# A change to a kernel

A Trainium2 kernel in raw Bass. Each change is traced through the code before it is run; then its result is given, and at the end why.

## The inputs

The reference program's inputs, by name, type and shape:

~~~text
L0_attn_x: float32 [8, 1024, 128]
L0_attn_qkv_w: float32 [128, 384]
L0_attn_qkv_b: float32 [384]
L0_attn_gate_w: float32 [128, 128]
L0_attn_gate_b: float32 [128]
L0_attn_ln_g: float32 [128]
L0_attn_ln_b: float32 [128]
L0_ffn_router_w: float32 [8, 128]
L0_ffn_router_b: float32 [8]
L0_ffn_temperature: float32 [1]
L0_ffn_wg: float32 [8, 128, 256]
L0_ffn_wp: float32 [8, 128, 256]
L0_ffn_wo: float32 [8, 256, 128]
~~~

## The kernel

This version passes the check below. Parts that the changes do not touch are left out, as marked.

~~~python
from contextlib import ExitStack
import concourse.bass as bass
from concourse import mybir
F32 = mybir.dt.float32
F32R = mybir.dt.float32r
BF16 = mybir.dt.bfloat16
I32 = mybir.dt.int32
U32 = mybir.dt.uint32
ALU = mybir.AluOpType
ACT = mybir.ActivationFunctionType
AX_X = mybir.AxisListType.X
LN_EPS = 1e-5
# ... lines 13 to 17 left out
def sparse_block_kernel(nc, x, qkv_w, qkv_b, gate_w, gate_b, ln_g, ln_b,
                        router_w, router_b, temperature, wg, wp, wo, out):
    P = nc.NUM_PARTITIONS
    B, T, D = x.shape
    E, _, FF = wg.shape
    C = T // P
    NT = B * C
    G = 4
    GW = G * P
    NG = NT // G
# ... lines 28 to 34 left out
    NBLOCK = NT // 2 + K - 1
    PAIRS = (NT - K + 1) // 2
    SINGLES = NT + K - 1 - 2 * PAIRS
    NE = PAIRS + SINGLES
    NB = 10
# ... lines 40 to 44 left out
    BASE, Z = slice(0, D), slice(D, 2 * D)
    GATE_UP, TOKEN, GATE_LOW, SLOT_UP = range(2 * D, 2 * D + 4)
    ROW_UP, ROW = 2 * D + 2, 2 * D + 4
# ... lines 48 to 67 left out
    with ExitStack() as ctx:
# ... lines 69 to 72 left out
        def steps(names):
            return [sem(name) for name in names.split()]
        rows = sb("rows", [P, NT, ROW])
        with ExitStack() as late:
            def last_use(name, shape, dt=F32):
                return late.enter_context(nc.sbuf_tensor(name, shape, dt))
            with nc.sbuf_tensor("w_plain", [P, 2, 4 * FF], F32) as w_plain:
# ... lines 80 to 89 left out
        ones = sb("ones", [P, P])
# ... lines 91 to 112 left out
        minus_one = sb("minus_one", [P, 1])
# ... lines 114 to 116 left out
        with nc.sbuf_tensor("w_first", [P, E * W_EXPERT - NT * LV], F32), nc.sbuf_tensor("lv", [P, NT, LV], F32) as lv:
# ... lines 118 to 129 left out
        r1p = sb("r1p", [P, NT])
        base_off = sb("base_off", [P, NT])
# ... lines 132 to 175 left out
        before_h = sb("before_h", [P, P], BF16)
# ... lines 177 to 204 left out
        need = sb("need", [1, PAIRS])
        need_first = sb("need_first", [1, PAIRS])
        need_no = sb("need_no", [1, PAIRS], I32)
        with ExitStack() as early:
            def first(name, shape, dt=F32):
                return early.enter_context(nc.sbuf_tensor(name, shape, dt))
            th = first("th", [P, GW])
            kg = first("kg", [P, GW])
# ... lines 213 to 218 stand in the diff
            scores = first("scores", [P, 2, G, P])
            state = first("state", [P, C, D1])
            den = first("den", [P, G])
            rden = first("rden", [P, G])
        xT_low = sb("xT_low", [P, 2, W], F32R)
        relu = sb("relu", [P, 2, FB * W])
        hT = sb("hT", [P, 3, FB, W])
        w_whole = sb("w_whole", [P, E, 2 * FF])
        psum = ctx.enter_context(nc.psum_tensor("psum", [P, 8, 512], F32))
        x_in = [sem(f"x_in{b}") for b in range(B)]
        (v_loaded, w_loaded, const_ready, lower_cleared, upper_cleared, scattered_soon, scattered_late, arrived) = steps(
# ... lines 230 to 237 stand in the diff
        (route_dve, route_act, route_pe) = steps("route_dve route_act route_pe")
        (projections_rounded, projections_divided, z_rounded, z_divided) = steps(
            "projections_rounded projections_divided z_rounded z_divided")
        (g_ready, k_ready, q_ready, th_done, kg_done, ek_done, eq_done, kp_done, qp_done) = steps(
            "g_ready k_ready q_ready th_done kg_done ek_done eq_done kp_done qp_done")
        (a_ready, a_masked, kt_ready, kt_saved, s_ready, s_saved, o_ready, den_step, row_done,
         o_chunk, chunk_step) = steps(
            "a_ready a_masked kt_ready kt_saved s_ready s_saved o_ready den_step row_done "
            "o_chunk chunk_step")
        (whole_loaded, w_rounded, w_divided, class_counted, pack_ready, gate_step, gates_summed, gates_inverted) = steps(
            "whole_loaded w_rounded w_divided class_counted pack_ready gate_step gates_summed gates_inverted")
        row_in = [sem(f"row_in{q}") for q in range(NB)]
        row_out = [sem(f"row_out{q}") for q in range(NB)]
        (row_turned, xT_rounded, xT_ready, w_copied, g_up, u_up, relu_done, h_done, wo_done,
         y_saved, landed) = steps(
            "row_turned xT_rounded xT_ready w_copied g_up u_up relu_done h_done wo_done y_saved landed")
# ... lines 254 to 259 stand in the diff
        SPLIT_AFTER = {3: 0, 4: 1, 6: 2, 8: 3, 10: 4, 13: 5}
        assert all(n > FREED_BY[e] for n, e in SPLIT_AFTER.items()) and FREED_BY[E - 1] == NG - 1
        BLOCKS = [(0, C), (C, 2 * C)] + [(t0, t0 + 2 * C) for t0 in range(2 * C, NT, 2 * C)]
        block_of = {t // G: k for k, block in enumerate(BLOCKS) for t in range(*block)}
        ACT_Z, DVE_Z, POOL_Z = (0, 1, 3, 5, 8, 11, 13), (6, 14), (2, 4, 7, 9, 10, 12, 15)
        ACT_ZT, DVE_ZT = (0, 1, 2, 3, 4, 6, 7, 8, 9, 14, 13, 12), (5, 11, 10, 15)
        ACT_LV, DVE_LV = (0, 1, 2, 3, 5, 7, 8, 9, 10, 13, 12, 14, 15), (4, 6, 11)
        TURN_ORDER = (0, 1, 2, 3, 4, 5, 6, 7, 8, 9, 11, 10, 14, 13, 12, 15)
        TURN_BANKS = ((0, 3, 6, 9, 14, 15), (1, 4, 7, 11, 13), (2, 5, 8, 10, 12))
        LV_BANKS = ((0, 2, 4, 6, 8, 11, 13, 14), (1, 3, 5, 7, 9, 10, 12, 15))
        turn_bank = {g: 4 + at for at, line in enumerate(TURN_BANKS) for g in line}
# ... lines 271 to 273 left out
        assert all(sorted(sum(lines, ())) == list(range(NG)) for lines in (
            (ACT_Z, DVE_Z, POOL_Z), (ACT_ZT, DVE_ZT), (ACT_LV, DVE_LV), TURN_BANKS, LV_BANKS))
# ... lines 276 to 287 left out
        ROUTE_BANK = 2
# ... lines 289 to 292 left out
        PLACES = [(0, ROUTE_BANK), (1, 4)]
# ... lines 294 to 299 left out
        def bank_q(n):
            return 1 if n <= EARLY else 2
# ... lines 302 to 310 left out
        def pack_reader(engine):
            packs = {}
            def expert(a, i):
                at = listed(a * NE + i)
                k = a * NPACK + at // PACK
                if k not in packs:
                    _, (packs[k],) = nc.values_load_multi_w_load_instructions(
                        packed_no[:, k:k + 1], engines=[engine], min_val=0, max_val=E ** PACK - 1, bass_reorder=False,
                        skip_runtime_bounds_check_because="eight class numbers below 8 in base 8")
# ... lines 320 to 323 left out
        def _(sp):
            for b in range(B):
                sp.dma_start(rows[:, b * C:(b + 1) * C, BASE], x_view[b]).then_inc(x_in[b], 16)
# ... lines 327 to 337 left out
            def load_row(n, source, columns):
# ... lines 339 to 341 left out
                first = sp.value_load(row_tile[:, n // NE, listed(n):listed(n) + 1], min_val=0, max_val=2 * NBLOCK)
                if n == 0:
                    sp.wait_ge(q_ready, NG - 1)
# ... lines 345 to 352 left out
                sp.dma_start(row[:, q, 0:tiles, 0:columns],
                             source.rearrange("(t p) r -> p t r", p=P)[:, bass.ds(first, tiles), :]).then_inc(row_in[q], 16)
            for e in range(1, E - 1):
                sp.wait_ge(o_ready, FREED_BY[e] + 1)
# ... lines 357 to 370 left out
        def _(pool):
            pool.memset(ones[:], 1.0).then_inc(const_ready, 1)
            pool.memset(ident[:], 0.0).then_inc(const_ready, 1)
            pool.memset(minus[:], -1.0 / P).then_inc(const_ready, 1)
            pool.memset(minus_one[:], -1.0).then_inc(const_ready, 1)
# ... lines 376 to 378 left out
            pool.memset(before_h[:], 1.0).then_inc(const_ready, 1)
# ... lines 380 to 385 left out
            count_up(rows[:, :, TOKEN].bitcast(U32), [[P, NT]], 0, 1)
# ... lines 387 to 393 left out
            pool.affine_select(out=before_h[:], in_=before_h[:], compare_op=ALU.is_ge, fill=0.0, base=-1,
# ... lines 395 to 403 left out
            pool.tensor_scalar(b_wide[:], ones[:], b_col[:], 1.0 / P, ALU.mult, ALU.mult)
# ... lines 405 to 409 left out
            def normalise(g):
                pool.wait_ge(scale_ready, block_of[g] + 1)
                for t in range(g * G, (g + 1) * G):
                    last = pool.tensor_scalar(rows[:, t, Z], rows[:, t, BASE], rs[:, 1, t:t + 1], z_off[:, t:t + 1],
                                              ALU.mult, ALU.add)
                last.then_inc(z_pool, 1)
# ... lines 416 to 443 left out
            pool.wait_ge(pack_ready, PACK + 5)
            for a in range(2):
                pool.affine_select(out=before_wide[:, a], in_=before_wide[:, a], compare_op=ALU.is_ge, fill=0.0,
                                   base=a * K - 1, pattern=[[1, K + 1]], channel_multiplier=-1).then_inc(pack_ready, 1)
            pool.wait_ge(pack_ready, PACK + 7)
            pool.memset(before_wide[0:K, 1], 0.0).then_inc(pack_ready, 1)
            pool.wait_ge(scale_ready, len(BLOCKS) + 1)
# ... lines 451 to 461 stand in the diff
                ins.then_inc(gate_step, 1)
                pool.wait_ge(gate_step, gates_done[0])
            pool.wait_ge(route_dve, RANKED_STEP)
            gate(pool.tensor_tensor(rC[:, :, 0:4], rC[:, :, 0:4], rC[:, :, 4:8], ALU.add))
            gate(pool.tensor_tensor(rC[:, :, 0:2], rC[:, :, 0:2], rC[:, :, 2:4], ALU.add))
            pool.tensor_tensor(first_low, is_low, top1, ALU.mult)
            pool.tensor_tensor(second_low, is_low, top2, ALU.mult)
# ... lines 469 to 471 left out
            pool.tensor_tensor(gate_scale, gate_scale, top2, ALU.add).then_inc(gates_summed, 1)
            pool.tensor_tensor(top2, top2, second_low, ALU.subtract)
            gate(pool.tensor_tensor(top1, top1, first_low, ALU.subtract))
            gate(pool.tensor_tensor(first_low, first_low, top2, ALU.add))
            pool.wait_ge(gates_inverted, 1)
            gate(pool.tensor_tensor(gate_scale, gate_scale, root2[:], ALU.mult))
            pool.tensor_tensor(second_low, second_low, top1, ALU.add)
# ... lines 479 to 484 stand in the diff
                for t in range(n * G, (n + 1) * G):
                    pool.wait_ge(row_done, t + 1)
                    pool.indirect_dma_start(by_lower, bass.IndirectOffsetOnAxis(ap=slot_u[:, t:t + 1], axis=0),
                                            rows[:, t, :], None)\
                        .then_inc(scattered_soon if t < SOON else scattered_late, 16)
                    if t == SOON:
                        pool.wait_ge(scattered_soon, 16 * SOON)
# ... lines 492 to 511 left out
            for n in range(NE, 2 * NE):
                q = n % NB
                for k in range(width(n)):
                    pool.wait_ge(y_saved, tiles_before(n) + k + 1)
                    pool.indirect_dma_start(out_rows, bass.IndirectOffsetOnAxis(
                        ap=row[:, q, k, TOKEN:TOKEN + 1].bitcast(U32), axis=0),
                        row[:, q, k, BASE], None, bounds_check=last_token, oob_is_err=False)\
# ... lines 519 to 522 left out
        def _(act):
# ... lines 524 to 530 left out
            def save_zT(g):
                act.wait_ge(zT_ready, TURN_ORDER.index(g) + 1)
                act.activation(zT[:, g * G:(g + 1) * G, :], psum[:, turn_bank[g], :].rearrange("p (g t) -> p g t", g=G),
                               ACT.Identity, bias=ones[:, 0:1]).then_inc(zT_act, 1)
            def root(k):
                t0, t1 = BLOCKS[k]
                act.wait_ge(var_ready, k + 1)
                act.activation(sq[:, :, t0:t1], va[:, :, t0:t1], ACT.Sqrt).then_inc(sqrt_out, 1)
            act.wait_ge(const_ready, NCONST)
            act.activation(rden[:, 0:1], ones[:, 0:1], ACT.Sqrt)
            def normalise(g):
                act.wait_ge(scale_ready, block_of[g] + 1)
                for t in range(g * G, (g + 1) * G):
                    last = act.activation(rows[:, t, Z], rows[:, t, BASE], ACT.Identity,
                                          bias=z_off[:, t:t + 1], scale=rs[:, 1, t:t + 1])
                last.then_inc(z_act, 1)
# ... lines 547 to 592 left out
            save_lv(14)
            save_lv(15)
            def tanh_gate(n):
                act.wait_ge(g_ready, n + 1)
                if n > 0:
                    act.wait_ge(kg_done, n)
                act.activation(th[:], psum[:, 0, :], ACT.Tanh, scale=0.5).then_inc(th_done, 1)
            def exp_query(n):
# ... lines 601 to 613 stand in the diff
                if n > 0:
                    act.wait_ge(s_ready, states_before(n))
                act.activation(ktok[:], psum[:, 3, :].rearrange("p (g t) -> p g t", g=G), ACT.Copy)\
                   .then_inc(kt_saved, 1)
            def save_state(n, c):
                b, cb = n // GB, G * (n % GB) + c
                if cb == C - 1:
                    return
                act.wait_ge(s_ready, (C - 1) * b + cb + 1)
                if b > 0:
                    act.wait_ge(o_ready, GB * (b - 1) + (1 if cb + 1 < G else 2))
                act.activation(state[:, cb + 1, :], psum[:, 5, 0:D1], ACT.Copy).then_inc(s_saved, 1)
            def round_expert(e):
                act.wait_ge(ew_loaded[e], 48)
                act.activation(w_split[:, e, HIGH], w_expert[:, e, LOW], ACT.Copy).then_inc(w_rounded, 1)
# ... lines 629 to 640 stand in the diff
            act.wait_ge(w_step, 6)
# ... lines 642 to 652 stand in the diff
            relu_key(2)
            save_kt(1)
            exp_query(2)
            tanh_gate(3)
# ... lines 657 to 666 stand in the diff
            save_state(2, 3)
            for n in range(EARLY, NG):
                ahead = n + 1 < NG
                if ahead:
                    tanh_gate(n + 1)
                save_kt(n)
                if SPLIT <= n + 2 < NG:
                    round_z(n + 2)
                save_state(n, 0)
                if ahead:
                    exp_query(n + 1)
                save_state(n, 1)
                if ahead:
                    exp_key(n + 1)
                save_state(n, 2)
                if ahead:
                    relu_key(n + 1)
                save_state(n, 3)
                if n in SPLIT_AFTER:
                    round_expert(SPLIT_AFTER[n])
                if n == NG - 2:
                    round_expert(E - 2)
            act.wait_ge(route_dve, TABLES_STEP)
            expert = pack_reader(mybir.EngineType.Activation)
            def copy_weights(n, number):
                if n >= 2:
                    act.wait_ge(u_up, n - 1)
                if width(n) == 1:
                    act.activation(w_plain[:, n % 2, 0:2 * FF], w_whole[:, bass.ds(number, 1), :].rearrange("p a f -> p (a f)"),
                                   ACT.Copy).then_inc(w_copied, 1)
                else:
                    act.activation(w_now[:, n % 2, :], w_split[:, bass.ds(number, 1), 0:4 * FF].rearrange("p a f -> p (a f)"),
                                   ACT.Copy).then_inc(w_copied, 1)
# ... lines 700 to 706 left out
            def save_relu(n):
                if n >= 2:
                    act.wait_ge(h_done, n - 1)
                if width(n) == 1:
                    act.wait_ge(u_up, n + 1)
                    act.activation(relu[:, n % 2, 0:FF], psum[:, 2 * (n % 2), 0:FF], ACT.Relu).then_inc(relu_done, 1)
                else:
                    act.wait_ge(g_up, n + 1)
                    act.activation(relu[:, n % 2], psum[:, 2 * (n % 2), :], ACT.Relu).then_inc(relu_done, 1)
# ... lines 716 to 739 left out
        def _(dve):
# ... lines 741 to 766 left out
            stat_count, stat_put, stat_link = chain_on(stat_step)
            def batch_stats(b):
                dve.wait_ge(x_in[b], 16)
                for t in range(b * C, (b + 1) * C):
                    last = dve.bn_stats(stats[:, t, :], rows[:, t, BASE])
                stat_put(last)
            def block_variances(k):
                ts = slice(*BLOCKS[k])
                dve.wait_ge(stat_step, stat_count[0])
# ... lines 776 to 781 left out
                dve.tensor_scalar(va[:, 1, ts], var[:, ts], 1.0 + LN_EPS, LN_EPS * LN_EPS, ALU.mult, ALU.add)\
                   .then_inc(var_ready, 1)
            def block_scales(k):
                ts = slice(*BLOCKS[k])
                dve.wait_ge(sqrt_out, k + 1)
                stat_link(dve.reciprocal(rs[:, :, ts], sq[:, :, ts]))
                dve.scalar_tensor_tensor(z_off[:, ts], m_sum[:, ts, 0], -0.5, rs[:, 1, ts], ALU.mult, ALU.mult)\
                   .then_inc(scale_ready, 1)
            def save_zT(g):
                dve.wait_ge(zT_ready, TURN_ORDER.index(g) + 1)
                dve.tensor_scalar(zT[:, g * G:(g + 1) * G, :], psum[:, turn_bank[g], :].rearrange("p (g t) -> p g t", g=G),
                                  1.0, None, ALU.add).then_inc(zT_dve, 1)
# ... lines 794 to 798 left out
            def normalise(g):
                dve.wait_ge(scale_ready, block_of[g] + 1)
                for t in range(g * G, (g + 1) * G):
                    last = dve.tensor_scalar(rows[:, t, Z], rows[:, t, BASE], rs[:, 1, t:t + 1], z_off[:, t:t + 1],
                                             ALU.mult, ALU.add)
                last.then_inc(z_dve, 1)
# ... lines 805 to 813 left out
            def gate_key(n):
                dve.wait_ge(th_done, n + 1)
                dve.wait_ge(k_ready, n + 1)
                if n > 0:
                    dve.wait_ge(ek_done, n)
                dve.scalar_tensor_tensor(kg[:], th[:], 1.0, psum[:, 1, :], ALU.add, ALU.mult).then_inc(kg_done, 1)
            def query(n):
                dve.wait_ge(eq_done, n + 1)
                if n >= 2:
                    dve.wait_ge(o_ready, n - 1)
                dve.scalar_tensor_tensor(qp[:, n % 2].rearrange("p g t -> p (g t)"), eq[:], 1.0, psum[:, bank_q(n), :],
                                         ALU.min, ALU.max).then_inc(qp_done, 1)
            def key(n):
                dve.wait_ge(ek_done, n + 1)
                dve.scalar_tensor_tensor(kp[:, n % 2].rearrange("p g t -> p (g t)"), ek[:], 1.0, rk[:],
                                         ALU.min, ALU.add).then_inc(kp_done, 1)
            def divide_projections():
                dve.wait_ge(projections_rounded, 1)
                dve.tensor_tensor(w_low[:, REST], w_in[:, REST], w_high[:, REST].bitcast(F32), ALU.subtract).then_inc(projections_divided, 1)
            def divide_z(n):
                dve.wait_ge(z_rounded, n - SPLIT + 1)
                dve.tensor_tensor(z_low(n), group(n), z_high(n).bitcast(F32), ALU.subtract).then_inc(z_divided, 1)
            def mask(n):
# ... lines 837 to 842 stand in the diff
                dve.tensor_scalar(den[:].rearrange("p (b k) -> p b k", b=2).unsqueeze(3), o[:, :, :, D:D1],
                                  DEN_EPS, None, ALU.add).then_inc(den_step, 1)
# ... lines 845 to 851 stand in the diff
                                             ALU.mult, ALU.add).then_inc(row_done, 1)
            def finish_last(c):
                dve.wait_ge(o_chunk, c + 1)
                o = psum[:, LAST_BANKS[c], 0:D1]
                dve.tensor_scalar(den[:, c:c + 1], o[:, D:D1], DEN_EPS, None, ALU.add).then_inc(chunk_step, 1)
# ... lines 857 to 863 stand in the diff
            def shift_rows(b0, b1):
                ts = slice(b0 * C, b1 * C)
                part = rA[:, ts, :]
                over_part = [P, (b1 - b0) * C, E]
                link(dve.tensor_tensor(score[:, ts, :], lv[:, ts, 0:E],
                                       root2[:, ts].unsqueeze(2).to_broadcast(over_part), ALU.mult))
                link(dve.tensor_tensor(part, score[:, ts, :], rbt[:].unsqueeze(1).to_broadcast(over_part), ALU.add))
# ... lines 871 to 876 left out
            def spread_maxima():
# ... lines 878 to 880 left out
                step(dve.tensor_reduce(cmax[:], psum[0:NT, ROUTE_BANK, 0:P], AX_X, ALU.max))
# ... lines 882 to 884 left out
            def shift_columns():
                dve.wait_ge(route_pe, PE_COL_SPREAD)
                link(dve.tensor_tensor(by_batch(rA[:]), by_batch(rA[:]), over_c(psum[:, ROUTE_BANK, 0:NT]), ALU.subtract))
# ... lines 888 to 893 left out
            def column_factors(s):
                dve.wait_ge(route_pe, PE_COL_SUM + s)
                link(dve.reciprocal(v64[:], psum[:, ROUTE_BANK, 0:NT]))
# ... lines 897 to 926 left out
            def tile_sums():
                dve.wait_ge(route_pe, PE_COUNTS)
                link(dve.tensor_copy(tile_sum[:], psum[0:NT, ROUTE_BANK, COUNT]))
                assert chain[0] == TILE_SUM_STEP
            def class_bounds():
                dve.wait_ge(route_pe, PE_CLASSES)
                link(dve.tensor_scalar(class_sum[:], psum[0:K2, ROUTE_BANK, COUNT][:, 0:1], float(W - 1), None, ALU.add))
                link(dve.tensor_scalar(class_tiles[:], class_sum[:], W.bit_length() - 1, None, ALU.arith_shift_right))
                dve.tensor_copy(class_tilesf[:], class_tiles[:]).then_inc(class_counted, 1)
                step(dve.tensor_copy(soon_sum[:], psum[0:K2, ROUTE_BANK, SOON_COUNT]))
# ... lines 937 to 942 left out
            def slots():
# ... lines 944 to 951 left out
                link(dve.tensor_copy(rows[:, :, SLOT_UP].bitcast(U32), slot[:, 1, :]))
# ... lines 953 to 982 left out
            dve.scalar_tensor_tensor(base_off[:], m_sum[:, :, 0], -0.5, rs[:, 0, :], ALU.mult, ALU.mult)
            dve.tensor_scalar(r1p[:], rs[:, 0, :], 1.0, None, ALU.add).then_inc(scale_ready, 1)
            stat_link(dve.tensor_tensor(root2[:], sq[:, 1, :], rs[:, 0, :], ALU.mult))
            dve.wait_ge(lv_act, ACT_LV.index(7) + 1)
            dve.wait_ge(lv_dve, DVE_LV.index(6) + 1)
            shift_rows(0, B // 2)
            save_zT(15)
            dve.wait_ge(lv_act, ACT_LV.index(10) + 1)
            dve.wait_ge(lv_dve, len(DVE_LV))
            shift_rows(B // 2, B - 2)
            dve.wait_ge(lv_act, len(ACT_LV))
            shift_rows(B - 2, B)
# ... lines 995 to 1027 stand in the diff
            key(3)
            def pair_bounds():
                link(dve.tensor_scalar(pair_sum[:], class_sum[:], -float(P), None, ALU.add))
                link(dve.tensor_scalar(pair_no[:], pair_sum[:], W.bit_length() - 1, None, ALU.arith_shift_right))
                link(dve.tensor_copy(pairs_f[:], pair_no[:]))
                link(dve.tensor_tensor(single_f[:], class_tilesf[:], pairs_f[:], ALU.subtract))
                dve.wait_ge(pack_ready, PACK + 8)
                step(dve.tensor_scalar(wide[:, 0], before_wide[:], pairs_f[:], None, ALU.mult))
                link(dve.tensor_scalar(soon_no[:], soon_sum[:], W.bit_length() - 1, None, ALU.arith_shift_right))
                link(dve.tensor_copy(soon_f[:], soon_no[:]))
                step(dve.tensor_scalar(wide[:, 2], before_wide[:], soon_f[:], None, ALU.mult))
                link(dve.tensor_scalar(wide[:, 1], before_wide[:], single_f[:], None, ALU.mult))
                assert chain[0] == WIDE_STEP, chain[0] - WIDE_STEP
            def save_bounds():
                dve.wait_ge(o_ready, EARLY + 1)
# ... lines 1043 to 1118 left out
                link(dve.tensor_copy(packed_no[:], packed[:]))
                assert chain[0] == TABLES_STEP, chain[0] - TABLES_STEP
            def divide_expert(e):
                dve.wait_ge(w_rounded, e + 1)
                dve.tensor_tensor(w_split[:, e, LOW], w_expert[:, e, LOW], w_split[:, e, HIGH].bitcast(F32), ALU.subtract)\
                   .then_inc(w_divided, 1)
            BEFORE_QUERY = {6: soon_ends, 8: lead_parts, 10: need_parts, 12: lead_waits, 13: need_sums}
            BEFORE_KEY = {4: class_lengths, 5: later_classes, 6: pair_parts, 7: pair_classes, 8: pair_tiles,
                          9: single_classes, 10: single_tiles, 11: single_changes, 12: single_places, 13: row_tiles,
                          14: entry_numbers}
            for n in range(EARLY, NG):
                finish(n - 1)
                if n == EARLY + 1:
                    save_bounds()
                mask(n)
                if n == EARLY:
                    pair_bounds()
                    divide_projections()
                if n + 1 < NG:
                    gate_key(n + 1)
                    if SPLIT <= n + 2 < NG:
                        divide_z(n + 2)
                    if n - 1 in SPLIT_AFTER:
# ... lines 1142 to 1144 left out
                    query(n + 1)
                    if n in BEFORE_KEY:
                        BEFORE_KEY[n]()
                    key(n + 1)
# ... lines 1149 to 1173 left out
            def save_y(n):
                dve.wait_ge(wo_done, n + 1)
                by = (GATE_LOW, GATE_UP)[n // NE]
                for k in range(width(n)):
                    target = row[:, n % NB, k, BASE]
# ... lines 1179 to 1196 left out
        def _(pe):
# ... lines 1198 to 1200 left out
            def wait_zT(g):
                if g in DVE_ZT:
                    pe.wait_ge(zT_dve, DVE_ZT.index(g) + 1)
                else:
                    pe.wait_ge(zT_act, ACT_ZT.index(g) + 1)
            def wait_lv(g):
                if g in DVE_LV:
                    pe.wait_ge(lv_dve, DVE_LV.index(g) + 1)
                else:
                    pe.wait_ge(lv_act, ACT_LV.index(g) + 1)
            def turn_z(g):
                if g in ACT_Z:
                    pe.wait_ge(z_act, ACT_Z.index(g) + 1)
                elif g in DVE_Z:
                    pe.wait_ge(z_dve, DVE_Z.index(g) + 1)
                else:
                    pe.wait_ge(z_pool, POOL_Z.index(g) + 1)
                if g in turned_before:
                    wait_zT(turned_before[g])
                for t in range(G):
                    last = pe.transpose(psum[:, turn_bank[g], t * P:(t + 1) * P], rows[:, g * G + t, Z], ident[:])
                last.then_inc(zT_ready, 1)
            def logits_values(g):
# ... lines 1224 to 1226 left out
                for t in range(G):
                    last = pe.matmul(psum[:, lv_bank[g] + t // 2, (t % 2) * (E + D):(t % 2 + 1) * (E + D)],
                                     zT[:, g * G + t, :], w_lv[:], start=True, stop=True)
                last.then_inc(lv_ready[g], 1)
# ... lines 1231 to 1274 left out
            def project(n, what):
                def product(target, w):
                    if n < SPLIT:
                        return pe.matmul(target, w_in[:, w], group(n), start=True, stop=True)
                    pe.matmul(target, w_high[:, w], z_high(n), start=True, stop=False)
                    pe.matmul(target, w_low[:, w], z_high(n), start=False, stop=False)
                    return pe.matmul(target, w_high[:, w], z_low(n), start=False, stop=True)
                if what == "g":
                    if n == SPLIT:
                        pe.wait_ge(projections_divided, 1)
                    if n >= SPLIT:
                        pe.wait_ge(z_divided, n - SPLIT + 1)
                    if n > 0:
                        pe.wait_ge(th_done, n)
                    product(psum[:, 0, :], WG).then_inc(g_ready, 1)
                if what == "k":
                    if n > EARLY + 1:
                        pe.wait_ge(kg_done, n)
                    elif n > 0:
                        pe.wait_ge(qp_done, n)
                    product(psum[:, 1, :], WK).then_inc(k_ready, 1)
                if what == "q":
                    if n <= EARLY:
                        pe.wait_ge(kg_done, n + 1)
                    elif n == EARLY + 1:
                        pe.wait_ge(route_dve, PLACED_STEP)
                    else:
                        pe.wait_ge(qp_done, n)
                    product(psum[:, bank_q(n), :], WQ).then_inc(q_ready, 1)
            def out_chunk(n, c):
                b, cb = n // GB, G * (n % GB) + c
                if c == 0:
                    pe.wait_ge(a_masked, n + 1)
                    if n > 0:
                        pe.wait_ge(row_done, n * G)
                if n == NG - 1:
                    o = psum[:, LAST_BANKS[c], 0:D1]
                else:
                    o = psum[:, 6 + c // 2, (c % 2) * D1:(c % 2 + 1) * D1]
                last = pe.matmul(o, scores[:, n % 2, c, :], lv[:, n * G + c, V1], start=True, stop=(cb == 0))
                if cb > 0:
                    pe.wait_ge(s_saved, (C - 1) * b + cb)
                    last = pe.matmul(o, qp[:, n % 2, c, :], state[:, cb, :], start=False, stop=True)
                if n == NG - 1:
                    last.then_inc(o_chunk, 1)
                elif c == G - 1:
                    last.then_inc(o_ready, 1)
            def add_state(n, c):
                b, cb = n // GB, G * (n % GB) + c
                if c == 0:
                    pe.wait_ge(kt_saved, n + 1)
                if cb < C - 1:
                    if b > 0 or cb > 0:
                        pe.wait_ge(s_saved, (C - 1) * b + cb)
                    pe.matmul(psum[:, 5, 0:D1], ktok[:, c, :], lv[:, n * G + c, V1],
                              start=(cb == 0), stop=True, skip_group_check=True).then_inc(s_ready, 1)
            def route_maxima():
                pe.wait_ge(route_dve, TOKEN_MAX)
                pe.transpose(psum[0:NT, ROUTE_BANK, 0:P], v64[:], ident[:]).then_inc(route_pe, 1)
            def route_spread():
                pe.wait_ge(route_dve, DIAG)
                pe.matmul(psum[:, ROUTE_BANK, 0:NT], ones[0:NT, :], diag[:], start=True, stop=True)\
                  .then_inc(route_pe, 1)
            def route_sums(s):
                pe.wait_ge(route_dve, col_summed(s))
                target = psum[:, ROUTE_BANK, 0:NT].rearrange("p (b e) -> p b e", e=E)
                weighted = rC[:].rearrange("p (b c) e -> p b c e", c=C)
                for c in range(C):
                    last = pe.matmul(target, ones[:], weighted[:, :, c, :], start=(c == 0), stop=(c == C - 1))
                last.then_inc(route_pe, 1)
            def route_counts():
                pe.wait_ge(route_dve, MEMBER_STEP)
                for a in range(2):
                    for k in range(K):
                        at = COUNT.start + a * K + k
                        last = pe.matmul(psum[0:NT, ROUTE_BANK, at:at + 1], member[:, a, k, :], ones_h[:, 0:1],
                                         start=True, stop=True)
                last.then_inc(route_pe, 1)
            def route_totals():
                pe.wait_ge(route_dve, TILE_SUM_STEP)
                pe.matmul(psum[0:K2, ROUTE_BANK, SOON_COUNT], tile_sum[:], before_h[0:NT, SOON:SOON + 1],
                          start=True, stop=True)
                pe.matmul(psum[0:K2, ROUTE_BANK, COUNT][:, 0:1], tile_sum[:], ones_h[0:NT, 0:1], start=True, stop=True)\
                  .then_inc(route_pe, 1)
            def route_places():
                pe.wait_ge(route_dve, CLASS_STEP)
                pe.wait_ge(a_masked, EARLY)
                for a, bank in PLACES:
                    place = psum[:, bank, 0:K * NT]
                    pe.matmul(place, before_h[:], member[:, a].rearrange("p k t -> p (k t)"), start=True, stop=False)
                    for k in range(K):
                        pe.matmul(place[:, k * NT:(k + 1) * NT],
                                  tile_sum[:, a * K + k:a * K + k + 1].to_broadcast([NT, P]), before_h[0:NT, 0:NT],
                                  start=False, stop=False)
                    last = pe.matmul(place.rearrange("p (k t) -> p k t", t=NT), tile_h[:],
                                     class_before[:, a * K:(a + 1) * K].unsqueeze(2).to_broadcast([K2, K, NT]),
                                     start=False, stop=True)
                last.then_inc(route_pe, 1)
# ... lines 1373 to 1376 left out
            def score(n):
                pe.wait_ge(kp_done, n + 1)
                pe.wait_ge(qp_done, n + 1)
                if n == EARLY:
# ... lines 1381 to 1383 left out
                for c in range(G):
                    last = pe.matmul(psum[:, 4, c * P:(c + 1) * P], kp[:, n % 2, c, :], qp[:, n % 2, c, :],
                                     start=True, stop=True)
                last.then_inc(a_ready, 1)
            def turn_key(n):
                if n > 0:
                    pe.wait_ge(kt_saved, n)
                for c in range(G):
                    last = pe.transpose(psum[:, 3, c * P:(c + 1) * P], kp[:, n % 2, c, :], ident[:])
                last.then_inc(kt_ready, 1)
            pe.wait_ge(w_step, 6)
            project(0, "g")
            project(0, "k")
            route_maxima()
            project(0, "q")
            route_spread()
            project(1, "g")
            project(1, "k")
            route_sums(0)
            score(0)
            project(1, "q")
            turn_key(0)
            project(2, "g")
            add_state(0, 0)
            route_sums(1)
            add_state(0, 1)
            project(2, "k")
            add_state(0, 2)
            score(1)
            out_chunk(0, 0)
            out_chunk(0, 1)
            add_state(0, 3)
            out_chunk(0, 2)
            out_chunk(0, 3)
            route_sums(2)
            turn_key(1)
            project(2, "q")
            project(3, "g")
            for c in range(G):
                add_state(1, c)
                out_chunk(1, c)
            score(2)
            turn_key(2)
            project(3, "k")
            add_state(2, 0)
            add_state(2, 1)
            add_state(2, 2)
            for _ in range(34):
                pe.matmul(psum[:, ROUTE_BANK, 0:P], before_h[:], before_h[:], start=True, stop=True)
            route_counts()
            route_totals()
            project(3, "q")
            route_places()
            add_state(2, 3)
            for c in range(G):
                out_chunk(2, c)
            for n in range(EARLY, NG):
                ahead = n + 1 < NG
                if ahead:
                    project(n + 1, "g")
                score(n)
                turn_key(n)
                if not ahead:
                    for c in range(G):
                        add_state(n, c)
                        out_chunk(n, c)
                    continue
                project(n + 1, "k")
                add_state(n, 0)
                project(n + 1, "q")
                add_state(n, 1)
                out_chunk(n, 0)
                out_chunk(n, 1)
                add_state(n, 2)
                if n == EARLY:
                    route_wide()
                out_chunk(n, 2)
                add_state(n, 3)
                out_chunk(n, 3)
            def turn_row(n):
# ... lines 1464 to 1468 left out
                for k in range(width(n)):
                    last = pe.transpose(psum[:, 6 + n % 2, k * P:(k + 1) * P], row[:, n % NB, k, Z], ident[:])
                last.then_inc(row_turned, 1)
            def up(n):
# ... lines 1473 to 1478 left out
                if width(n) == 1:
                    for half, signal in enumerate((g_up, u_up)):
                        for f in range(FB):
                            at = half * FF + f * P
                            last = pe.matmul(psum[:, 2 * (n % 2), at:at + P], w_plain[:, n % 2, at:at + P],
                                             xT_plain[:, n % 2, 0:P], start=True, stop=True)
                        last.then_inc(signal, 1)
                    return
                x_high, x_low = xT_high[:, n % 2, :], xT_low[:, n % 2, :]
                for half, signal in enumerate((g_up, u_up)):
                    for f in range(FB):
# ... lines 1490 to 1494 left out
                        last = pe.matmul(target, low, x_high, start=False, stop=True)
                    last.then_inc(signal, 1)
            def down(n, number):
# ... lines 1498 to 1503 left out
                for k in range(width(n)):
                    for f in range(FB):
                        weights = w_down[:, bass.ds(number, 1), f * D:(f + 1) * D].rearrange("p a d -> p (a d)")
                        last = pe.matmul(psum[:, 4 + n % 2, k * D:(k + 1) * D], hT[:, n % 3, f, k * P:(k + 1) * P],
                                         weights, start=(f == 0), stop=(f == FB - 1))
                last.then_inc(wo_done, 1)
# ... lines 1510 to 1545 left out
~~~

## The check

Each version is built for the chip and then run in the instruction-level simulator with its race detector on. The run must end, and the outputs must be finite and agree with the reference within bounds. A version can fail by a data race, a semaphore race, a deadlock, NaN or inf, wrong values, a read of memory that it has not written, or a refusal by the build. The simulator fills memory that was never written with NaN and refuses most reads of bytes that still belong to an earlier tile.

## Change 1, to the kernel above

~~~diff
--- before.py
+++ after.py
@@ -213,6 +213,7 @@
             ek = first("ek", [P, GW])
             rk = first("rk", [P, GW])
             eq = first("eq", [P, GW])
+            rq = first("rq", [P, GW])
             kp = first("kp", [P, 2, G, P])
             qp = first("qp", [P, 2, G, P])
             ktok = first("ktok", [P, G, P])
@@ -230,8 +231,8 @@
             "v_loaded w_loaded const_ready lower_cleared upper_cleared scattered_soon scattered_late arrived")
         (rw_loaded, rw_pe, rw_step, w_scaled, w_summed, w_sum_saved, w_step) = steps(
             "rw_loaded rw_pe rw_step w_scaled w_summed w_sum_saved w_step")
-        (stat_step, var_ready, sqrt_out, scale_ready, z_act, z_dve, z_pool, zT_ready, zT_act, zT_dve, base_done) = steps(
-            "stat_step var_ready sqrt_out scale_ready z_act z_dve z_pool zT_ready zT_act zT_dve base_done")
+        (stat_step, var_ready, sqrt_out, scale_ready, z_act, z_dve, z_pool, zT_ready, zT_act, zT_dve, base_act, base_pool, below) = steps(
+            "stat_step var_ready sqrt_out scale_ready z_act z_dve z_pool zT_ready zT_act zT_dve base_act base_pool below")
         lv_ready = [sem(f"lv_ready{g}") for g in range(NG)]
         (v_biased, w_lv_ready, lv_act, lv_dve) = steps("v_biased w_lv_ready lv_act lv_dve")
         ew_loaded = [sem(f"ew_loaded{e}") for e in range(E)]
@@ -254,6 +255,7 @@
         WQ, WK, WG, WV = (slice(i * D, (i + 1) * D) for i in range(4))
         REST = slice(0, 3 * D)
         EARLY = 3
+        ACT_BASE = 8
         SPLIT = EARLY + 2
         NCONST = 10 + 4 + 6 + 1
         FREED_BY = [((e + 1) * W_EXPERT - E * W_EXPERT + NT * LV - 1) // (G * LV) for e in range(E)]
@@ -451,11 +453,31 @@
             pool.wait_ge(z_act, len(ACT_Z))
             pool.wait_ge(z_dve, len(DVE_Z))
             pool.wait_ge(z_pool, len(POOL_Z))
-            for n in range(NG):
+            def move_base(n):
                 for t in range(n * G, (n + 1) * G):
                     last = pool.tensor_scalar(rows[:, t, BASE], rows[:, t, BASE], r1p[:, t:t + 1],
                                               base_off[:, t:t + 1], ALU.mult, ALU.add)
-                last.then_inc(base_done, 1)
+                last.then_inc(base_pool, 1)
+            def query(n):
+                pool.wait_ge(eq_done, n + 1)
+                if n >= 2:
+                    pool.wait_ge(o_ready, n - 1)
+                pool.tensor_tensor(qp[:, n % 2].rearrange("p g t -> p (g t)"), eq[:], rq[:], ALU.add).then_inc(qp_done, 1)
+            def key(n):
+                pool.wait_ge(ek_done, n + 1)
+                pool.tensor_tensor(kp[:, n % 2].rearrange("p g t -> p (g t)"), ek[:], rk[:], ALU.add).then_inc(kp_done, 1)
+            move_base(8)
+            move_base(9)
+            move_base(10)
+            key(0)
+            query(0)
+            key(1)
+            query(1)
+            move_base(11)
+            move_base(12)
+            key(2)
+            query(2)
+            move_base(13)
             gates_done = [0]
             def gate(ins):
                 gates_done[0] += 1
@@ -479,6 +501,8 @@
             gate(pool.tensor_tensor(gate_scale, gate_scale, root2[:], ALU.mult))
             pool.tensor_tensor(rows[:, :, GATE_LOW], first_low, gate_scale, ALU.mult)
             gate(pool.tensor_tensor(rows[:, :, GATE_UP], second_low, gate_scale, ALU.mult))
+            move_base(14)
+            move_base(15)
             pool.wait_ge(lower_cleared, 16)
             pool.wait_ge(route_dve, SLOTS_STEP)
             for n in range(NG):
@@ -601,13 +625,27 @@
                 act.wait_ge(q_ready, n + 1)
                 if n > 0:
                     act.wait_ge(qp_done, n)
+                if n < EARLY:
+                    act.activation(eq[:], psum[:, bank_q(n), :], ACT.Relu, bias=ones[:, 0:1], scale=-1.0).then_inc(below, 1)
+                    act.activation(rq[:], psum[:, bank_q(n), :], ACT.Relu, bias=minus_one[:])
+                    act.wait_ge(below, 2 * n + 2)
+                    act.activation(eq[:], eq[:], ACT.Exp, scale=-1.0).then_inc(eq_done, 1)
+                    return
                 act.activation(eq[:], psum[:, bank_q(n), :], ACT.Exp, bias=minus_one[:]).then_inc(eq_done, 1)
             def exp_key(n):
                 act.wait_ge(kg_done, n + 1)
                 if n > 0:
                     act.wait_ge(kp_done, n)
+                if n < EARLY:
+                    act.activation(ek[:], kg[:], ACT.Relu, scale=-1.0).then_inc(below, 1)
+                    act.activation(rk[:], kg[:], ACT.Relu)
+                    act.wait_ge(below, 2 * n + 1)
+                    act.activation(ek[:], ek[:], ACT.Exp, scale=-1.0).then_inc(ek_done, 1)
+                    return
                 act.activation(ek[:], kg[:], ACT.Exp)
             def relu_key(n):
+                if n < EARLY:
+                    return
                 act.activation(rk[:], kg[:], ACT.Relu).then_inc(ek_done, 1)
             def save_kt(n):
                 act.wait_ge(kt_ready, n + 1)
@@ -629,12 +667,23 @@
             def round_z(n):
                 act.wait_ge(q_ready, n - 1)
                 act.activation(z_high(n), group(n), ACT.Copy).then_inc(z_rounded, 1)
+            def move_base(n):
+                if n == 0:
+                    act.wait_ge(scale_ready, len(BLOCKS) + 1)
+                    act.wait_ge(z_act, len(ACT_Z))
+                    act.wait_ge(z_dve, len(DVE_Z))
+                    act.wait_ge(z_pool, len(POOL_Z))
+                for t in range(n * G, (n + 1) * G):
+                    last = act.activation(rows[:, t, BASE], rows[:, t, BASE], ACT.Identity, bias=base_off[:, t:t + 1],
+                                          scale=r1p[:, t:t + 1])
+                last.then_inc(base_act, 1)
             tanh_gate(0)
             act.wait_ge(route_dve, SHIFTED)
             act.activation(rB[:], rA[:], ACT.Exp).then_inc(route_act, 1)
             exp_key(0)
             relu_key(0)
             exp_query(0)
+            move_base(0)
             act.wait_ge(route_dve, COL_SHIFTED)
             act.activation(rB[:], rA[:], ACT.Exp).then_inc(route_act, 1)
             tanh_gate(1)
@@ -642,11 +691,14 @@
             act.activation(w_high[:, REST], w_in[:, REST], ACT.Copy).then_inc(projections_rounded, 1)
             exp_key(1)
             relu_key(1)
+            move_base(1)
             exp_query(1)
             save_kt(0)
+            move_base(2)
             save_state(0, 0)
             tanh_gate(2)
             save_state(0, 1)
+            move_base(3)
             save_state(0, 2)
             save_state(0, 3)
             exp_key(2)
@@ -657,10 +709,14 @@
             save_state(1, 0)
             save_state(1, 1)
             save_state(1, 2)
+            move_base(4)
             save_kt(2)
+            move_base(5)
             save_state(2, 0)
             save_state(2, 1)
             save_state(2, 2)
+            move_base(6)
+            move_base(7)
             exp_key(3)
             relu_key(3)
             exp_query(3)
@@ -837,6 +893,11 @@
                 dve.wait_ge(a_ready, n + 1)
                 dve.tensor_tensor(scores[:, n % 2], psum[:, 4, :].rearrange("p (g t) -> p g t", g=G),
                                   causal[:].unsqueeze(1).to_broadcast([P, G, P]), ALU.mult).then_inc(a_masked, 1)
+            def wait_base(n):
+                if n < ACT_BASE:
+                    dve.wait_ge(base_act, n + 1)
+                else:
+                    dve.wait_ge(base_pool, n - ACT_BASE + 1)
             def finish(n):
                 dve.wait_ge(o_ready, n + 1)
                 o = psum[:, 6:8, 0:2 * D1].rearrange("p b (k x) -> p b k x", x=D1)
@@ -845,7 +906,7 @@
                 dve.wait_ge(den_step, 2 * n + 1)
                 dve.reciprocal(rden[:], den[:]).then_inc(den_step, 1)
                 dve.wait_ge(den_step, 2 * n + 2)
-                dve.wait_ge(base_done, n + 1)
+                wait_base(n)
                 for t in range(G):
                     acc = rows[:, n * G + t, BASE]
                     dve.scalar_tensor_tensor(acc, o[:, t // 2, t % 2, 0:D], rden[:, t:t + 1], acc,
@@ -857,7 +918,7 @@
                 dve.wait_ge(chunk_step, 2 * c + 1)
                 dve.reciprocal(rden[:, c:c + 1], den[:, c:c + 1]).then_inc(chunk_step, 1)
                 dve.wait_ge(chunk_step, 2 * c + 2)
-                dve.wait_ge(base_done, NG)
+                wait_base(NG - 1)
                 acc = rows[:, (NG - 1) * G + c, BASE]
                 dve.scalar_tensor_tensor(acc, o[:, 0:D], rden[:, c:c + 1], acc, ALU.mult, ALU.add)\
                    .then_inc(row_done, 1)
@@ -995,33 +1056,27 @@
             gate_key(0)
             spread_maxima()
             shift_columns()
-            query(0)
             weigh_rows(0)
-            key(0)
             gate_key(1)
             column_factors(0)
             row_factors()
             weigh_rows(1)
             mask(0)
-            query(1)
-            key(1)
             column_factors(1)
             row_factors()
+            gate_key(2)
             weigh_rows(2)
-            gate_key(2)
             mask(1)
             finish(0)
             column_factors(2)
             first_best()
-            query(2)
-            key(2)
+            gate_key(3)
             second_best()
             members()
             mask(2)
+            finish(1)
             tile_sums()
-            gate_key(3)
             class_bounds()
-            finish(1)
             query(3)
             invert_gates()
             slots()
~~~

### Trace

1. Hunks, in order.
 - `rq` [P, 512] fp32 joins the `early` buffers.
 - `base_done` becomes `base_act`, `base_pool`, `below`; `ACT_BASE = 8`.
 - Pool: `move_base(8..15)`, `query(0..2)` and `key(0..2)` replace the loop over NG. They write `rows` BASE, `qp`, `kp` and increment `base_pool`, `qp_done`, `kp_done`.
 - ACT: for n < 3, `exp_query` and `exp_key` become Relu, Relu, Exp, and `relu_key` returns.
 - ACT: `move_base(0..7)` is spread through its stream.
 - DVE: `wait_base` replaces the `base_done` waits; `query(0..2)` and `key(0..2)` leave; `gate_key(2)`, `gate_key(3)` and `finish(1)` move earlier.

2. Arithmetic. The old query was max(min(exp(p-1),1),p), with p in PSUM. The new one is relu(1-p), negated under Exp, plus relu(p-1). For p ≤ 1 this is exp(p-1)+0; for p > 1 it is 1+(p-1)=p. The old key was min(exp(k),1)+relu(k); the new one is exp(-relu(-k))+relu(k). Both are equal up to rounding. Values do not change.

3. `below`. Does each wait match its own increment? ACT order is key0, query0, key1, query1, key2, query2. Increments reach 1..6; the waits are 2n+1 = 1,3,5 and 2n+2 = 2,4,6. Only ACT touches it, so the in-place `eq` and `ek` reads follow their writes.

4. `rq` and `rk` to Pool. `rq` is written before the Exp that carries `eq_done`, and `rk` before the Exp that carries `ek_done`. The Trainium skill gives ScalarE a strict FIFO, and the old `exp_key`/`relu_key` pair already signalled both writes by the later one. Pool waits `eq_done, n + 1` and `ek_done, n + 1`. Overwrites wait `qp_done, n` and `kp_done, n`. For n=3 these are 3, all from Pool.

5. `ek_done` counts once per n: from `exp_key` for 0..2, from `relu_key` from 3 on. Can DVE's `query(3)` increment `qp_done` beside Pool's? It waits `eq_done` 4, which ACT gives only after `qp_done` 3. `key(3)` is tied the same way through `kp_done` 3. The two sources are ordered.

6. Reuse of `kp[0]` by Pool `key(2)`: PE reads it in `score(0)` and `turn_key(0)`. `ek_done` 3 comes after ACT's `save_kt(0)`, which waits `kt_ready` 1, so both reads are over. Reuse of `qp[0]` by `query(2)`: `pool.wait_ge(o_ready, n - 1)` with n=2 waits for `out_chunk(0, 3)`. DVE `query(3)` waits `o_ready` 2; `key(3)` comes behind `save_kt(1)` on ACT.

7. PSUM bank 1. ACT is now the reader of q(0..2), twice each. PE `project(n+1,"k")` waits `qp_done, n + 1`, which Pool gives after `eq_done`, after both reads. `project(n,"q")` waits `kg_done, n + 1`, so `gate_key(n)` has left the bank. Pool reads only SBUF (`eq`, `rq`, `ek`, `rk`), as its lack of PSUM access requires.

8. `kg` reuse: `gate_key(n)` waits `ek_done, n`, after both Relu reads of `kg`. For `gate_key(3)` that is 3. Removed DVE waits on `eq_done` 1..3: could `weigh_rows(0)` have relied on one? `eq_done` 1 precedes ACT's second `rB` exponential, so that wait never covered it. Its route wait is in left-out lines.

9. Base move on ACT. `base_off` and `r1p` come from DVE, the latter with the last `scale_ready`. `move_base(0)` waits `scale_ready, len(BLOCKS) + 1` and all three z semaphores, so every `normalise` read of BASE is over. Calls run 0,1,2,...,7, and `finish(n)` waits n+1. Pool runs 8..15 in order; `finish(8)` waits 1, `finish(14)` waits 7, `finish_last` waits 8. The accumulations follow their own base write.

10. Deadlock, first trip. DVE `gate_key(0)` lets PE do q(0), then `route_spread`; `shift_columns` follows. ACT does key0, query0, `move_base(0)`, then the second routing Exp for `weigh_rows(0)`. Pool gives `qp_done` 1, PE k(1), `k_ready` 2, and DVE `gate_key(1)` goes. `mask(0)` follows `score(0)`.

11. `gate_key(2)` before `weigh_rows(2)`: it needs `k_ready` 3. PE k(2) comes after `route_sums(1)` (fed by `weigh_rows(1)`, already run), `add_state(0,1)` (`s_saved` 1, ACT after `exp_query(1)` and `save_kt(0)`) and `qp_done` 2. ACT `tanh_gate(2)` needs `kg_done` 2. No cycle.

12. `gate_key(3)` before `second_best`, `members` and `mask(2)`: it needs PE k(3), after `route_sums(2)` (`weigh_rows(2)` done), q(2) (`kg_done` 3 done), `out_chunk(1,*)` (`a_masked` 2 and `row_done` 4, from `mask(1)` and `finish(0)` done), and `score(2)` (Pool `key(2)`, `query(2)`). Pool needs `ek_done` 3, `eq_done` 3 and `o_ready` 1. Pool reaches them before its `RANKED_STEP` wait, so it does not wait on DVE here. PE's wait for `MEMBER_STEP` stands after k(3).

13. `finish(1)` before `tile_sums`: `o_ready` 2 is before `route_counts` on PE, and `base_act` 2 is early. `query(3)` needs q(3), after `route_totals`, whose `TILE_SUM_STEP` DVE has given. Pool's gates then wait `gates_inverted`, given after `query(3)`. `move_base(14)` and `(15)` follow the gates, long before `finish(14)` must run. This closes too.

14. Space and aliasing. With P=D=128, FF=256, W=256, C=8, E=8, as inferred from the shapes, `early` grows from 28,736 to 30,784 bytes, while the later `xT_low` to `w_whole` take 28,672. So the peak may rise by 2,048 bytes. The full total cannot be formed from the printed lines. `hT` [6144, 12288) now lies over `rk`, `eq`, `rq`; `w_whole` [12288, 28672) over `kp`, `qp`, `ktok`, `scores` and part of `state`. It newly covers `kp[0]`, last read at n=14, while it formerly covered `kp[1]`, read at n=15. The load's wait is left out, but one good for the n=15 reads covers n=14.

15. Operands: fp32 `tensor_tensor` on Pool with equal [P, 512] shapes; ACT with `[P, 1]` scale and bias, as `normalise` uses. `ones` and `minus_one` are written before ACT's `const_ready` wait. Two more semaphores are a small growth.

16. Weighing. Nothing certain fails. The riskiest new access is Pool `key(2)` over `kp[0]`, closed through `act.wait_ge(kt_ready, n + 1)` ahead of `exp_key(2)`. The remaining doubt is the extra 2 KiB in a tightly packed SBUF, and the left-out waits. The forecast is a pass.

Verdict before the run: it passes the check (chance of passing: 82 in 100).

### Result

The version failed with a data race.

~~~text
PsumBankConflict: PSUM bank conflict (core 0): PE WRITE(psum) and the earlier DVE READ(psum) both use PSUM bank 2, partitions 0-31, and nothing orders them: the earlier instruction is DVE instruction #173 and engine PE is only synchronized with DVE instructions through #172.
Prior Instruction I-4760 : DVE Reciprocal wait:S[route_pe]>=5 out=[dt.float32@v64_set:[[64, 128], [1, 64]]] in=[dt.float32@psum_set+1024:[[4096, 128], [1, 64]]]  update:S[route_dve]++1
Current Instruction I-6335 :  PE Matmult out=[dt.float32@psum_set+1024:[[4096, 128], [1, 128]]] in=[dt.bfloat16@before_h_set:[[128, 128], [1, 128]], dt.bfloat16@before_h_set:[[128, 128], [1, 128]]] start_tensor_calc=True stop_tensor_calc=True tile_size=(128, 128) tile_position=(0, 0) 
~~~

## Trying a fix

PE's current matmult is a filler of `for _ in range(34)`, writing `ROUTE_BANK`, bank 2. The earlier DVE #173, waiting `route_pe` 5, is the `v64` reciprocal of `column_factors(2)`. PE reaches only #172, which is `finish(0)` by the `row_done` 4 wait. Formerly `score(2)` and `project(3, "k")` waited for counts from DVE's `query(2)` and `key(2)`, both after that reciprocal; moving them to Pool cut this edge. PE must see a later DVE count before the fillers. `kg_done` 4 serves: `gate_key(3)` follows the reciprocal, while `MEMBER_STEP` would hold the fillers until their wait is over. Same slip: `score(1)` writes bank 4, read by `mask(0)`, formerly ahead of DVE's `query(1)`; printed lines show no edge, so `a_masked` is awaited.

~~~diff
--- before.py
+++ after.py
@@ -1431,4 +1431,6 @@
                           start=True, stop=True).then_inc(route_pe, 1)
             def score(n):
+                if n > 0:
+                    pe.wait_ge(a_masked, n)
                 pe.wait_ge(kp_done, n + 1)
                 pe.wait_ge(qp_done, n + 1)
@@ -1484,4 +1486,5 @@
             add_state(2, 1)
             add_state(2, 2)
+            pe.wait_ge(kg_done, EARLY + 1)
             for _ in range(34):
                 pe.matmul(psum[:, ROUTE_BANK, 0:P], before_h[:], before_h[:], start=True, stop=True)
~~~

`kg_done` 4 puts the fillers after the reciprocal. It needs `k_ready` 4 from the matmuls before them, and DVE gives `MEMBER_STEP` only after `gate_key(3)`, so no new cycle arises. `mask(0)` needs `score(0)` and work before `weigh_rows(1)`, both ahead of `score(1)` on PE; later `a_masked` waits were already implied. No memory or semaphore is added. The remaining risk is a left-out line that leaned on DVE's old `qp_done` or `kp_done`. Chance of passing: 86 in 100.

The patched version passed the check.

The run confirms that waiting for `kg_done` 4 before the fillers cures the bank 2 race; the patched version was not run on a chip. The `a_masked` wait was not tested alone. The failing run named no bank 4 conflict, although `score(1)` precedes the fillers on PE, so an order may already stand in left-out lines, such as 1381 to 1383 of `score`. "Same slip" is therefore not shown for bank 4, and that wait is a precaution.

## Why change 1 failed

The deciding rule is in the message: two engines use one PSUM bank, on shared partitions, with nothing ordering them. The Trainium skill states that a TensorE write meeting a VectorE read on one bank and quadrant raises an error and can return wrong data. A chip is exposed too: an early filler write also replaces the sums. Before the change, PE's waits for DVE's own `qp_done` and `kp_done` protected these lines.

The trace in hindsight. Step 16, "Nothing certain fails", rests on a place no step visited: the loop `for _ in range(34)`, which writes `ROUTE_BANK`. Step 7 checked only bank 1. Step 8 listed waits that DVE lost ("Removed DVE waits on `eq_done` 1..3") but not the increments it stopped giving. Step 12 walked PE past `score(2)` and found "Pool `key(2)`, `query(2)`" for deadlock only.

The missing question was what each PE wait on `qp_done` or `kp_done` had told PE about DVE. It also leads to `score(1)` and `mask(0)` on bank 4, for which the printed lines of the failing version show no edge. The patched version waits at both places.

The counts in steps 3 to 6 and 9, and the byte sums in step 14, hold on recount. The riskiest access named in step 16 was not the one that failed.

To carry over. When a semaphore's producer moves to another engine, list every later access on the waiting engine that relied on the old producer's program order, including filler matmuls whose results nobody reads, and find a remaining wait, direct or through other engines, that orders each of them, for SBUF bytes as well as for PSUM banks.
